# A change to a kernel

A Trainium2 kernel in raw Bass. Each change is traced through the code before it is run; then its result is given, and at the end why.

## The inputs

The reference program's inputs, by name, type and shape:

~~~text
x: float32 [625, 512]
src: int32 [10000]
dst: int32 [10000]
L0_gnn_W1: float32 [512, 512]
L0_gnn_b1: float32 [512]
L0_gnn_W2: float32 [512, 512]
L0_gnn_b2: float32 [512]
L0_ffn_gate_w: float32 [8, 512]
L0_ffn_gate_b: float32 [8]
L0_ffn_w1: float32 [8, 512, 2048]
L0_ffn_b1: float32 [8, 2048]
L0_ffn_w2: float32 [8, 2048, 512]
L0_ffn_b2: float32 [8, 512]
L1_gnn_W1: float32 [512, 512]
L1_gnn_b1: float32 [512]
L1_gnn_W2: float32 [512, 512]
L1_gnn_b2: float32 [512]
L1_ffn_gamma_norm: float32 [512]
L1_ffn_Wq_w: float32 [512, 16384]
L1_ffn_Wq_b: float32 [16384]
L1_ffn_Wkv_w: float32 [512, 2048]
L1_ffn_Wkv_b: float32 [2048]
L1_ffn_aw1_w: float32 [1024, 100]
L1_ffn_aw1_b: float32 [100]
L1_ffn_aw2_w: float32 [100, 100]
L1_ffn_aw2_b: float32 [100]
L1_ffn_wz_g1: float32 [16384]
L1_ffn_wz_w1: float32 [16384, 1024]
L1_ffn_wz_b1: float32 [1024]
L1_ffn_wz_g2: float32 [1024]
L1_ffn_wz_w2: float32 [1024, 512]
L1_ffn_wz_b2: float32 [512]
~~~

## The kernel

This version passes the check below. Parts that the changes do not touch are left out, as marked.

~~~python
import concourse.bass as bass
from concourse import mybir
from contextlib import ExitStack
STOP = None
class Queues:
    def __init__(self):
        self.items = {e: [] for e in ("pe", "v", "a", "g", "sp")}
        self.count = {e: 0 for e in self.items}
        self.signalled = {e: set() for e in self.items}
    def op(self, eng, fn, *waits):
        for w in flat(waits):
            self.items[eng].append(("wait", w))
            if w[0] != "dma":
                self.signalled[w[0]].add(w[1])
        n = self.count[eng]
        self.count[eng] += 1
        self.items[eng].append(("op", fn, n))
        return (eng, n)
    def last(self, eng):
        return (eng, self.count[eng] - 1) if self.count[eng] else None
    def play(self, eng, q, sems):
        value = {e: {n: k + 1 for k, n in enumerate(sorted(s))} for e, s in self.signalled.items()}
        seen = {}
        for item in self.items[eng]:
# ... lines 25 to 30 left out
            else:
                ins = item[1](q)
                if item[2] in self.signalled[eng]:
                    ins.then_inc(sems[eng], 1)
def flat(ws):
    out = []
    for w in ws:
        if w is None:
            continue
        if isinstance(w, list):
            out += flat(w)
        else:
            out.append(w)
    return out
class Chain:
    def __init__(self, Q, *start):
        self.Q, self.last = Q, list(start)
    def do(self, eng, fn, *waits):
        self.last = [self.Q.op(eng, fn, self.last, *waits)]
        return self.last[0]
    def v(self, fn, *w):
        return self.do("v", fn, *w)
    def a(self, fn, *w):
        return self.do("a", fn, *w)
    def g(self, fn, *w):
        return self.do("g", fn, *w)
    def pe(self, fn, *w):
        return self.do("pe", fn, *w)
def program(nc, I, out):
    f32, f32r, f16, i32 = mybir.dt.float32, mybir.dt.float32r, mybir.dt.float16, mybir.dt.int32
    ALU, ACT, AX = mybir.AluOpType, mybir.ActivationFunctionType, mybir.AxisListType
    Q = Queues()
    T5, P, D, NP = 5, 125, 512, 628
    HALF = NP // 2
    MAXN, EPS = 1.0 - 0.004, 1e-15
    NE, CAP, CS = 8, 93, 94
    BASE = 16512
    ctx = ExitStack()
    with ctx:
        def sem(name):
            return ctx.enter_context(nc.semaphore(name))
        place = {}
        def at(name, shape, dt, off):
            size = 4 if dt in (f32, f32r, i32) else 2
            n = size
            for k in shape[1:]:
                n *= k
            place[name] = off + (n + 31) // 32 * 32
            assert BASE + off + n <= nc.sbuf_usable_end, (name, off, n)
            return nc.alloc_sbuf_tensor_at(name, shape, dt, offset=BASE + off)
        def after(name):
            return place[name]
        PS = ctx.enter_context(nc.psum_tensor("PS", [128, 8, 512], f32))
        esem = {e: sem(f"e_{e}") for e in ("pe", "v", "a", "g")}
        X = at("X", [P, T5, D], f32, 0)
        ident = at("ident", [128, 128], f32, after("X"))
        ones = at("ones", [128, 128], f32, after("ident"))
        SM = at("SM", [128, 512], f32, after("ones"))
        bqT = at("bqT", [128, 128], f32, after("SM"))
        g1T = at("g1T", [128, 128], f32, after("bqT"))
        b1T = at("b1T", [128, 128], f32, after("g1T"))
# ... lines 92 to 94 left out
        CTO = after("hm")
        CT = at("CT", [P, T5, NP], f32, CTO)
        RAWO = after("CT")
        RAW = [at(f"RAW{k}", [128, 4, 512], f32, RAWO + 8192 * k) for k in range(8)]
        SCR = RAWO + 8 * 8192
        cols = [0]
        def sm(n):
            c = cols[0]
            cols[0] += n
            assert cols[0] <= 512
            return SM[0:P, c:c + n]
# ... lines 106 to 117 left out
        NFIRST = len(srcs)
# ... lines 119 to 134 left out
        loaded = {}
        def slot_of(n):
            return n % 8 if n < NFIRST else (n - NFIRST) % 4
        def fill():
            while state["next"] < len(srcs):
# ... lines 140 to 149 left out
                state["next"] += 1
        def chunk(n):
            return RAW[slot_of(n)], loaded[n]
        def release(n, *toks):
            slot_free[slot_of(n)] = flat(toks)
            fill()
        ndma = [0]
        def dma(dst, src, *waits, name=None):
            s = sem(f"s_d{ndma[0]}")
            ndma[0] += 1
            Q.op("sp", lambda q: q.dma_start(dst, src).then_inc(s, 16), *waits)
            return ("dma", s, 16, f"d{ndma[0]}")
        def row(name):
            return I[name].rearrange("(a n) -> a n", a=1)
        def barrier():
            toks = [Q.last(e) for e in ("pe", "v", "a", "g")]
            for e in ("pe", "v", "a", "g"):
                for w in flat(toks):
                    if w[0] != e or e != "pe":
                        Q.items[e].append(("wait", w))
                        Q.signalled[w[0]].add(w[1])
            return flat(toks)
        bank = [[] for _ in range(8)]
        def V(fn, *w):
            return Q.op("v", fn, *w)
        def A(fn, *w):
            return Q.op("a", fn, *w)
        def G(fn, *w):
            return Q.op("g", fn, *w)
        def mm(o, l, r, start, stop, *w, skip=False):
            if skip:
                return Q.op("pe", lambda q: q.matmul(o, l, r, start=start, stop=stop, skip_group_check=True), *w)
            return Q.op("pe", lambda q: q.matmul(o, l, r, start=start, stop=stop), *w)
        def tr(o, i, idn, *w):
            return Q.op("pe", lambda q: q.transpose(o, i, idn), *w)
        def tt(o, a, b, op):
            return lambda q: q.tensor_tensor(out=o, in0=a, in1=b, op=op)
        def ts(o, a, s1, s2, op0, op1=None):
            if op1 is None:
                return lambda q: q.tensor_scalar(o, a, s1, None, op0)
            return lambda q: q.tensor_scalar(o, a, s1, s2, op0, op1)
        def stt(o, a, s, b, op0, op1, acc=None):
            if acc is None:
                return lambda q: q.scalar_tensor_tensor(out=o, in0=a, scalar=s, in1=b, op0=op0, op1=op1)
            return lambda q: q.scalar_tensor_tensor(out=o, in0=a, scalar=s, in1=b, op0=op0, op1=op1, accum_out=acc)
        def act(o, i, f, bias=None, scale=None, acc=None):
            kw = {}
            if bias is not None:
                kw["bias"] = bias
            if scale is not None:
                kw["scale"] = scale
            if acc is not None:
                kw["accum_out"] = acc
            return lambda q: q.activation(o, i, f, **kw)
        def cp(o, i):
            return lambda q: q.tensor_copy(o, i)
        def rcp(o, i):
            return lambda q: q.reciprocal(o, i)
        def power(o, i, e):
            return lambda q: q.tensor_tensor(out=o, in0=i, in1=e, op=ALU.pow)
        A0 = SCR
        U = at("U", [P, T5, D], f32, A0)
        UT = at("UT", [128, 4, NP], f32, after("U"))
        WT1 = at("WT1", [128, 4, 512], f32, after("UT"))
        WT2 = at("WT2", [128, 4, 512], f32, after("WT1"))
        M = at("M", [P, T5, D], f32, after("WT2"))
        TT = at("TT", [P, T5, D], f32, after("M"))
        SQ = at("SQ", [128, 4, NP], f32, after("TT"))
        Y1 = at("Y1", [P, D], f32, after("SQ"))
        Y2 = at("Y2", [P, D], f32, after("Y1"))
        JA = at("JA", [128, NP], f32, after("Y2"))
        JV = at("JV", [128, NP], f32, after("JA"))
        NOH = 6
        OH = at("OH", [P, NOH, 2, 626], f16, after("JV"))
# ... lines 224 to 249 left out
        def sqrt_(c, o, i):
            n = i.shape[1]
            c.g(power(o, i, hp[0:i.shape[0], 0:n]), t_const)
        def layernorm(c, U):
            st = sm(30)
            mv = sm(10)
            rs = sm(5)
            for t in range(T5):
                c.v(lambda q, t=t: q.bn_stats(st[:, 6 * t:6 * t + 6], X[:, t, :]))
            for t in range(T5):
                c.v(lambda q, t=t: q.bn_aggr(mv[:, 2 * t:2 * t + 2], st[:, 6 * t:6 * t + 6]))
            c.v(ts(rs, mv[:, 1:10:2], 1e-5, None, ALU.add))
            c.g(power(rs, rs, hm[0:P, 0:5]), t_const)
            for t in range(T5):
                c.v(ts(U[:, t, :], X[:, t, :], mv[:, 2 * t:2 * t + 1], rs[:, t:t + 1], ALU.subtract, ALU.mult))
        def transpose_tokens(src, dst_evac, *w):
            toks = []
            for f in range(4):
                b0, b1 = 2 * f, 2 * f + 1
                for t in range(T5):
                    o = PS[:, b0, P * t:P * t + P] if t < 4 else PS[:, b1, 0:P]
                    tk = tr(o, src[:, t, 128 * f:128 * f + 128], ident[0:P, 0:P], t_id, bank[b0], bank[b1], *w)
                r = dst_evac(f, PS[:, b0, 0:500], PS[:, b1, 0:P], tk)
                bank[b0] = bank[b1] = flat([r])
                toks.append(r)
            return flat(toks)
        def evac_plain(dst):
            def go(f, pa, pb, tk):
                if f % 2:
                    return [A(act(dst[:, f, 0:500], pa, ACT.Copy), tk), A(act(dst[:, f, 500:625], pb, ACT.Copy), tk)]
                return [V(cp(dst[:, f, 0:500], pa), tk), V(cp(dst[:, f, 500:625], pb), tk)]
            return go
# ... lines 282 to 315 left out
        def bias_point(c, Y, d):
            ss, y2, y21 = sm(1), sm(1), sm(1)
            c.a(act(JA[0:P, 0:D], Y[:, :], ACT.Square, acc=ss), d)
            cc, _ = expmap_scale(c, ss, None)
            c.v(ts(Y[:, :], Y[:, :], cc, None, ALU.mult))
            c.a(act(JA[0:P, 0:D], Y[:, :], ACT.Square, acc=y2))
            c.v(ts(y21, y2, 1.0, None, ALU.add))
            return y2, y21
# ... lines 324 to 383 left out
        ch = Chain(Q)
        ch.last = [d_x]
# ... lines 386 to 391 left out
        def weight_T(n, WT, b0):
            W, d = chunk(n)
            toks = []
            for i in range(4):
                b = b0 + i
                for o in range(4):
                    tk = tr(PS[:, b, 128 * o:128 * o + 128], W[:, o, 128 * i:128 * i + 128], ident[:, :], t_id, d, bank[b])
                ev = V(cp(WT[:, i, :], PS[:, b, :]), tk) if i % 2 else A(act(WT[:, i, :], PS[:, b, :], ACT.Copy), tk)
                bank[b] = [ev]
                toks.append(ev)
            release(n, tk)
            return toks
        t_w1 = weight_T(0, WT1, 0)
        t_w2 = weight_T(1, WT2, 4)
        def token_matmul(src, W, b_of, *w):
            out_ = []
            for t in range(T5):
                b = b_of(t)
                for k in range(4):
                    tk = mm(PS[0:P, b, :], src[:, k, P * t:P * t + P], W[:, k, :], k == 0, k == 3, bank[b], *w)
                out_.append(tk)
            return out_
        mx = token_matmul(UT, WT1, lambda t: t, t_ut, t_w1)
        t_m = []
        for t in range(T5):
            t_m.append(A(act(M[:, t, :], PS[0:P, t, :], ACT.Copy), mx[t]))
            bank[t] = [t_m[-1]]
        for k, (dst, n) in enumerate(((bqT, 128), (g1T, 128), (b1T, 128), (miT, 20))):
            tk = tr(PS[:, 7, 128 * k:128 * k + n], vrow[0:n, k, :], ident[0:n, 0:n], t_id, d_v, bank[7])
        for k, (dst, n) in enumerate(((bqT, 128), (g1T, 128), (b1T, 128), (miT, 20))):
            t_vec = A(act(dst[:, 0:n], PS[:, 7, 128 * k:128 * k + n], ACT.Copy), tk)
        bank[7] = [t_vec]
        t_ef = [V(cp(edgf[:, 0, :], edgi[:, 0, :]), d_e1), V(cp(edgf[:, 1, :], edgi[:, 1, :]), d_e2)]
        ys1 = bias_point(ch, Y1, d_y1)
        ys2 = bias_point(ch, Y2, d_y2)
        S = sm(5)
# ... lines 428 to 430 left out
        for c in range(80):
            r = c % NOH
            t_s = V(ts(OH[:, r, 0, :], io16[:, :], edgf[:, 0, c:c + 1], None, ALU.is_equal), t_io, t_ef, oh_free[r])
            t_d = V(ts(OH[:, r, 1, :], io16[:, :], edgf[:, 1, c:c + 1], None, ALU.is_equal), t_io, t_ef, oh_free[r])
            for m in range(T5):
                l = OH[:, r, 0, P * m:P * m + P]
                b = 5 if m < 4 else 6
                o = 113 * m if m < 4 else 0
                mm(PS[0:P, m, :], l, OH[:, r, 1, 0:512], c == 0, c == 79, t_s, t_d, bank[m])
                tk = mm(PS[0:P, b, o:o + 113], l, OH[:, r, 1, 512:625], c == 0 and m in (0, 4), c == 79, bank[b], skip=True)
            oh_free[r] = [tk]
            if c >= 1 and c % 2 == 0:
                next(rows, None)
        for _ in rows:
            pass
        t_ct = [V(lambda q: q.memset(CT[:, :, 625:NP], 0.0))]
        for m in range(T5):
            b = 5 if m < 4 else 6
            o = 113 * m if m < 4 else 0
            e1 = A(act(CT[:, m, 0:512], PS[0:P, m, :], ACT.Copy), tk)
            e2 = V(cp(CT[:, m, 512:625], PS[0:P, b, o:o + 113]), tk)
            bank[m] = [e1]
            bank[b] = [e2]
            t_ct.append(V(tt(CT[:, m, P * m:P * m + P], CT[:, m, P * m:P * m + P], ident[0:P, 0:P], ALU.add), e1, e2, t_id))
        for m in range(T5):
            for k in range(T5):
                tk = mm(PS[0:P, 7, m:m + 1], CT[:, k, P * m:P * m + P], ones[0:P, 0:1], k == 0, k == 4, t_ct, t_const, bank[7])
        dis = SM[0:P, 507:512]
        ch.v(cp(dis, PS[0:P, 7, 0:5]), tk)
        bank[7] = list(ch.last)
        ch.g(power(dis, dis, hm[0:P, 0:5]))
        def scaled(c, S):
            c.v(tt(S, S, dis, ALU.mult))
            for t in range(T5):
                c.v(ts(TT[:, t, :], M[:, t, :], S[:, t:t + 1], None, ALU.mult))
            return list(c.last)
        def aggregate_T(src, *w):
            out_ = []
            for f in range(4):
                for h in range(2):
                    b = 2 * f + h
                    for k in range(T5):
                        tk = mm(PS[:, b, 0:HALF], src[:, k, 128 * f:128 * f + 128], CT[:, k, HALF * h:HALF * h + HALF],
                                k == 0, k == 4, bank[b], *w)
                out_.append(tk)
            return out_
        def pair(f):
            return PS[:, 2 * f:2 * f + 2, 0:HALF]
        def halves(ap):
            return ap.rearrange("p (h n) -> p h n", h=2)
# ... lines 481 to 484 left out
        for f in range(4):
            e1 = V(cp(halves(UT[:, f, :]), pair(f)), ag[f])
            e2 = A(act(halves(SQ[:, f, :]), halves(UT[:, f, :]), ACT.Square), e1)
            bank[2 * f] = bank[2 * f + 1] = [e1]
            t_u2.append(e1)
            t_sq.append(e2)
        for t in range(T5):
            for k in range(4):
                tk = mm(PS[0:P, 7, t:t + 1], SQ[:, k, P * t:P * t + P], ones[:, 0:1], k == 0, k == 3, t_sq, bank[7])
        mx = token_matmul(UT, WT2, lambda t: t, t_u2, t_w2)
        t_m = []
        for t in range(T5):
            t_m.append(A(act(M[:, t, :], PS[0:P, t, :], ACT.Copy), mx[t]))
            bank[t] = [t_m[-1]]
        ssu2, S2 = sm(5), sm(5)
        ch.v(cp(ssu2, PS[0:P, 7, 0:5]), tk)
        bank[7] = list(ch.last)
        ch.last += t_m
        for _ in gcn0_rows(ch, M, ssu2, dis, Y2, ys2, S2):
# ... lines 504 to 507 left out
        for t in range(T5):
            for k in range(T5):
                tk = mm(PS[0:P, t, :], CT[:, k, P * t:P * t + P], TT[:, k, :], k == 0, k == 4, bank[t], t_T)
            t_ag.append(tk)
        for t in range(T5):
            ch.a(act(JA[0:P, 0:D], PS[0:P, t, :], ACT.Square, acc=ss3[:, t:t + 1]), t_ag[t])
        c3, _ = expmap_scale(ch, ss3, dis)
        for t in range(T5):
            ch.v(stt(X[:, t, :], PS[0:P, t, :], c3[:, t:t + 1], X[:, t, :], ALU.mult, ALU.add))
            bank[t] = list(ch.last)
        def finish():
            s = sem("s_out")
            Q.op("sp", lambda q: q.dma_start(out.rearrange("(t p) d -> p t d", p=P), X[:, :, :]).then_inc(s, 16), ch.last)
            Q.items["sp"].append(("wait", ("dma", s, 16, "out")))
            for k in range(8):
                Q.items["sp"].append(("wait", ("dma", s_raw[k], slot_count[k], f"raw{k}")))
        def moe():
            bt = barrier()
            cols[0] = 0
            U = at("mU", [P, T5, D], f32, SCR)
            XFH = at("XFH", [P, T5, D], f32r, after("mU"))
            XFL = at("XFL", [P, T5, D], f32r, after("XFH"))
            UT = at("mUT", [128, 4, NP], f32, after("XFL"))
            gw = at("gw", [8, D], f32, after("mUT"))
            gwT = at("gwT", [128, 4, 8], f32, after("gw"))
            gb = at("gb", [P, 8], f32, after("gwT"))
            LG = at("LG", [P, T5, 8], f32, after("gb"))
            WM = at("WM", [P, T5, 8], f32, after("LG"))
            WSP = at("WSP", [P, T5, 8, 2], f32r, after("WM"))
            c4 = at("c4", [P, 2, T5, 64], f32, after("WSP"))
            LT8 = at("LT8", [P, 64], f32, after("c4"))
            WMT = at("WMT", [8, 625], f32, after("LT8"))
            SEL = at("SEL", [8, 8, P], f32, after("WMT"))
            BIGM = at("BIGM", [P, 625], f32, after("SEL"))
            io94 = at("io94", [P, CS], f32, after("BIGM"))
            WB = at("WB", [P, 625], f32, after("io94"))
            JU = at("JU", [P, 625], f32, after("WB"))
            PO = at("PO", [P, T5, CS], f32r, after("JU"))
            PT = at("PT", [CS, 2, 625], f32r, after("PO"))
            XG = at("XG", [128, 2, 4 * CS], f32, after("PT"))
            GE = at("GE", [128, 16, CS], f32, after("XG"))
            B2 = at("B2", [CS, 2, D], f32, after("GE"))
            OT = at("OT", [CS, D], f32, after("B2"))
            OS = at("OS", [CS, 2, D], f32r, after("OT"))
            OSL = at("OSL", [CS, 2, D], f32r, after("OS"))
            d_gw = dma(gw[:, :], I["L0_ffn_gate_w"], bt)
            d_gb = dma(gb[:, :], row("L0_ffn_gate_b").broadcast_to([P, 8]), bt)
            cg = Chain(Q)
            cg.g(lambda q: q.memset(LT8[:, :], 1.0))
            cg.g(lambda q: q.affine_select(out=LT8[:, :].rearrange("p (a b) -> p a b", a=8), in_=LT8[:, :].rearrange("p (a b) -> p a b", a=8),
                                           compare_op=ALU.is_gt, fill=0.0, base=0, pattern=[[1, 8], [-1, 8]], channel_multiplier=0))
            cg.g(lambda q: q.memset(SEL[:, :, :], 0.0))
            cg.g(lambda q: q.affine_select(out=SEL[:, :, :], in_=SEL[:, :, :], compare_op=ALU.not_equal, fill=1.0, base=0,
                                           pattern=[[-1, 8], [0, P]], channel_multiplier=1))
            cg.g(lambda q: q.memset(BIGM[:, :], 1.0))
            cg.g(lambda q: q.affine_select(out=BIGM[:, 500:625], in_=BIGM[:, 500:625], compare_op=ALU.is_gt, fill=0.0, base=0,
                                           pattern=[[-1, P]], channel_multiplier=1))
            cg.g(lambda q: q.iota(io94[:, :], pattern=[[1, CS]], base=0, channel_multiplier=0, allow_small_or_imprecise_dtypes=True))
            t_c = cg.g(lambda q: q.memset(io94[:, CAP:CS], -1.0))
            layernorm(ch, U)
            t_U = list(ch.last)
            for t in range(T5):
                hi = A(act(XFH[:, t, :], U[:, t, :], ACT.Copy), t_U)
                t_xf = G(tt(XFL[:, t, :], U[:, t, :], XFH[:, t, :].bitcast(f32), ALU.subtract), hi)
            t_ut = transpose_tokens(U, evac_plain(UT), t_U)
            for k in range(4):
                tk = tr(PS[:, 7, 8 * k:8 * k + 8], gw[:, 128 * k:128 * k + 128], ident[0:8, 0:8], d_gw, bank[7])
            t_g = V(cp(gwT[:, :, :], PS[:, 7, 0:32].rearrange("p (a b) -> p a b", a=4)), tk)
            bank[7] = [t_g]
            for t in range(T5):
                for k in range(4):
                    tk = mm(PS[0:P, 6, 8 * t:8 * t + 8], UT[:, k, P * t:P * t + P], gwT[:, k, :], k == 0, k == 3, t_ut, t_g, bank[6])
            ch.v(tt(LG[:, :, :], PS[0:P, 6, 0:40].rearrange("p (t e) -> p t e", t=T5), gb[:, :].unsqueeze(1).broadcast_to([P, T5, 8]), ALU.add), tk, d_gb)
            bank[6] = list(ch.last)
            m5, s5 = sm(5), sm(5)
            def b8(ap):
                return ap.unsqueeze(2).broadcast_to([P, T5, 8])
            ch.v(lambda q: q.tensor_reduce(out=m5, in_=LG[:, :, :], axis=AX.X, op=ALU.max))
            ch.v(tt(LG[:, :, :], LG[:, :, :], b8(m5), ALU.subtract))
            ch.a(act(LG[:, :, :], LG[:, :, :], ACT.Exp))
            ch.v(lambda q: q.tensor_reduce(out=s5, in_=LG[:, :, :], axis=AX.X, op=ALU.add))
            ch.v(rcp(s5, s5))
            ch.v(tt(LG[:, :, :], LG[:, :, :], b8(s5), ALU.mult))
            for t in range(T5):
                a_ = LG[:, t, :].unsqueeze(1).broadcast_to([P, 8, 8])
                b_ = LG[:, t, :].unsqueeze(2).broadcast_to([P, 8, 8])
                g4 = c4[:, 0, t, :].rearrange("p (a b) -> p a b", a=8)
                e4 = c4[:, 1, t, :].rearrange("p (a b) -> p a b", a=8)
                ch.v(tt(g4, a_, b_, ALU.is_gt))
                ch.v(tt(e4, a_, b_, ALU.is_equal))
                ch.v(tt(c4[:, 1, t, :], c4[:, 1, t, :], LT8[:, :], ALU.mult), t_c)
            ch.v(tt(c4[:, 0, :, :], c4[:, 0, :, :], c4[:, 1, :, :], ALU.add))
            R8 = sm(40)
            r8 = R8.rearrange("p (t e) -> p t e", t=T5)
            ch.v(lambda q: q.tensor_reduce(out=r8, in_=c4[:, 0, :, :].rearrange("p t (a b) -> p t a b", a=8), axis=AX.X, op=ALU.add))
            ch.v(ts(R8, R8, 2.0, None, ALU.is_lt))
            ch.v(tt(LG[:, :, :], LG[:, :, :], r8, ALU.mult))
            ch.v(ts(R8, R8, -1.0, None, ALU.add))
            ch.v(tt(WM[:, :, :], LG[:, :, :], r8, ALU.add))
            ch.v(cp(WSP[:, :, :, 0], LG[:, :, :]))
            ch.v(tt(WSP[:, :, :, 1], LG[:, :, :], WSP[:, :, :, 0].bitcast(f32), ALU.subtract))
            t_wsp = list(ch.last)
            for t in range(T5):
                o = PS[0:8, 4, P * t:P * t + P] if t < 4 else PS[0:8, 5, 0:P]
                tk = tr(o, WM[:, t, :], ident[0:P, 0:P], ch.last, bank[4], bank[5])
            ch.v(cp(WMT[:, 0:500], PS[0:8, 4, 0:500]), tk)
            t_wmt = [ch.v(cp(WMT[:, 500:625], PS[0:8, 5, 0:P]))]
            bank[4] = bank[5] = t_wmt
            st = {"po": [], "pt": [[], []], "xg": [[], []], "wb": [], "rank": None, "b2": [[], []], "os": [[], []]}
            rk = [SM[0:P, 100 + 10 * k:110 + 10 * k] for k in range(2)]
            sw = [SM[0:CS, 130 + 4 * k:134 + 4 * k] for k in range(2)]
            def rank(e):
                k = e % 2
                for (b, lo, hi) in ((4, 0, 512), (5, 512, 625)):
                    tk = mm(PS[0:P, b, 0:hi - lo], SEL[:, e, :], WMT[:, lo:hi], True, True, t_wmt, t_c, bank[b])
                e1 = A(act(WB[:, 0:512], PS[0:P, 4, :], ACT.Copy), tk, st["wb"])
                e2 = A(act(WB[:, 512:625], PS[0:P, 5, 0:113], ACT.Copy), tk)
                bank[4], bank[5] = [e1], [e2]
                c = Chain(Q)
                for t in range(T5):
                    n = P * (t + 1)
                    c.v(lambda q, t=t: q.tensor_scalar(JU[:, :], WB[:, :], WM[:, t, e:e + 1], None, ALU.is_gt, ALU.add, accum_out=rk[k][:, t:t + 1]), e1, e2)
                    c.v(stt(JU[:, 0:n], WB[:, 0:n], WM[:, t, e:e + 1], BIGM[:, 500 - P * t:625], ALU.is_equal, ALU.mult, acc=rk[k][:, 5 + t:6 + t]))
                st["wb"] = list(c.last)
                c.v(tt(rk[k][:, 0:5], rk[k][:, 0:5], rk[k][:, 5:10], ALU.add))
                for t in range(T5):
                    c.v(ts(PO[:, t, :], io94[:, :], rk[k][:, t:t + 1], None, ALU.is_equal), st["po"] if t == 0 else None)
                st["rank"] = list(c.last)
            def dispatch(e):
                k = e % 2
                for t in range(T5):
                    o = PS[0:CS, 4, P * t:P * t + P] if t < 4 else PS[0:CS, 5, 0:P]
                    tk = tr(o, PO[:, t, :].bitcast(f32), ident[0:P, 0:P], st["rank"], bank[4], bank[5])
                e1 = A(act(PT[:, k, 0:500], PS[0:CS, 4, 0:500], ACT.Copy), tk, st["pt"][k])
                e2 = A(act(PT[:, k, 500:625], PS[0:CS, 5, 0:P], ACT.Copy), tk)
                bank[4], bank[5] = [e1], [e2]
                for t in range(T5):
                    tk = mm(PS[0:CS, 7, 0:2], PO[:, t, :], WSP[:, t, e, :], t == 0, t == 4, t_wsp, bank[7])
                a1 = V(cp(sw[k][:, 0:2], PS[0:CS, 7, 0:2]), tk)
                a2 = V(tt(sw[k][:, 2:3], sw[k][:, 0:1], sw[k][:, 1:2], ALU.add), a1)
                bank[7] = [a1]
                for f in range(4):
                    for t in range(T5):
                        for i, xf in enumerate((XFH, XFL)):
                            tk = mm(PS[:, 6, CS * f:CS * f + CS], xf[:, t, 128 * f:128 * f + 128], PO[:, t, :],
                                    t == 0 and i == 0, t == 4 and i == 1, t_xf, bank[6])
                e3 = V(cp(XG[:, k, :], PS[:, 6, 0:4 * CS]), tk, st["xg"][k])
                bank[6] = [e3]
                st["po"] = [tk]
                return {"xg": [e3], "pt": [e1, e2], "sw": [a2]}
            def load_b2(e):
                return dma(B2[:, e % 2, :], I["L0_ffn_b2"][e:e + 1, :].broadcast_to([CS, D]), bt, st["b2"][e % 2])
            n0 = 2
            rank(0)
            now = dispatch(0)
            d_b2 = load_b2(0)
            ge_free = []
            for e in range(NE):
                k = e % 2
                t_ge = []
                for c in range(4):
                    W, d = chunk(n0 + 8 * e + c)
                    b = c % 2
                    for j in range(4):
                        for kk in range(4):
                            tk = mm(PS[:, b, CS * j:CS * j + CS], W[:, kk, 128 * j:128 * j + 128], XG[:, k, CS * kk:CS * kk + CS],
                                    kk == 0, kk == 3, d, now["xg"], bank[b])
                    release(n0 + 8 * e + c, tk)
                    for j in range(4):
                        jj = 4 * c + j
                        g = A(act(GE[:, jj, :], PS[:, b, CS * j:CS * j + CS], ACT.Gelu, bias=b1T[:, 16 * e + jj:16 * e + jj + 1]), tk, ge_free, t_vec)
                    bank[b] = [g]
                    t_ge.append(g)
                st["xg"][k] = [tk]
                if e + 1 < NE:
                    rank(e + 1)
                    d_b2n = load_b2(e + 1)
                for c in range(4):
                    W, d = chunk(n0 + 8 * e + 4 + c)
                    for kk in range(4):
                        tk = mm(PS[0:CS, 2, :], GE[:, 4 * c + kk, :], W[:, kk, :], c == 0 and kk == 0, c == 3 and kk == 3, d, t_ge[c], bank[2])
                    release(n0 + 8 * e + 4 + c, tk)
                ge_free = [tk]
                o1 = V(tt(OT[:, :], PS[0:CS, 2, :], B2[:, k, :], ALU.add), tk, d_b2)
                bank[2] = [o1]
                st["b2"][k] = [o1]
                o2 = V(ts(OT[:, :], OT[:, :], sw[k][:, 2:3], None, ALU.mult), o1, now["sw"])
                o3 = V(cp(OS[:, k, :], OT[:, :]), o2, st["os"][k])
                o4 = V(tt(OSL[:, k, :], OT[:, :], OS[:, k, :].bitcast(f32), ALU.subtract), o3)
                this = now
                if e + 1 < NE:
                    now = dispatch(e + 1)
                    d_b2 = d_b2n
                for t in range(T5):
                    b = 3 if t % 2 else 2
                    mm(PS[0:P, b, :], PT[:, k, P * t:P * t + P], OS[:, k, :], True, False, o3, this["pt"], bank[b])
                    tk = mm(PS[0:P, b, :], PT[:, k, P * t:P * t + P], OSL[:, k, :], False, True, o4)
                    xo = V(tt(X[:, t, :], X[:, t, :], PS[0:P, b, :], ALU.add), tk)
                    bank[b] = [xo]
                st["os"][k] = st["pt"][k] = [tk]
            ch.last = [xo]
        def gnn1():
            bt = barrier()
            cols[0] = 0
            U = at("gU", [P, T5, D], f32, SCR)
            TT = at("gT", [P, T5, D], f32, after("gU"))
            UT = at("gUT", [128, 4, NP], f32, after("gT"))
            BB = at("gB", [P, 2, D], f32, after("gUT"))
            d_b = [dma(BB[:, k, :], row(f"L1_gnn_b{k + 1}").broadcast_to([P, D]), bt) for k in range(2)]
            n0 = 2 + 64
            layernorm(ch, U)
            for t in range(T5):
                ch.v(ts(TT[:, t, :], U[:, t, :], dis[:, t:t + 1], None, ALU.mult))
            t_T = list(ch.last)
            for k in range(2):
                ag = aggregate_T(TT, t_T)
                t_u = []
                for f in range(4):
                    e1 = V(cp(halves(UT[:, f, :]), pair(f)), ag[f]) if f % 2 else A(act(halves(UT[:, f, :]), pair(f), ACT.Copy), ag[f])
                    bank[2 * f] = bank[2 * f + 1] = [e1]
                    t_u.append(e1)
                W, d = chunk(n0 + k)
                mx = token_matmul(UT, W, lambda t: t, t_u, d)
                release(n0 + k, mx[-1])
                for t in range(T5):
                    v1 = V(stt(U[:, t, :], PS[0:P, t, :], dis[:, t:t + 1], BB[:, k, :], ALU.mult, ALU.add), mx[t], d_b[k])
                    bank[t] = [v1]
                    if k == 0:
                        v2 = V(ts(TT[:, t, :], U[:, t, :], 0.0, dis[:, t:t + 1], ALU.max, ALU.mult), v1)
                    else:
                        v2 = V(tt(X[:, t, :], X[:, t, :], U[:, t, :], ALU.add), v1)
                    t_T = [v2]
            ch.last = [v2]
        def ffn1():
            bt = barrier()
            cols[0] = 0
            L, NG, NH = 100, 8, 128
            SC = 1.0 / 128 ** 0.5
            KCH = at("KCH", [128, NG, L], f32r, CTO)
            KCL = at("KCL", [128, NG, L], f32r, after("KCH"))
            QH = at("QH", [128, NP], f32r, after("KCL"))
            QL = at("QL", [128, NP], f32r, after("QH"))
            assert after("QL") <= RAWO
            WS = [[at(f"WS{k}{p}", [128, 2048], f32r, SCR + 8192 * (2 * k + p)) for p in range(2)] for k in range(4)]
            XO = SCR + 65536
            XH = at("XH", [128, 4, NP], f32r, XO)
            XL = at("XL", [128, 4, NP], f32r, after("XH"))
            VO = after("XL")
            VCH = at("VCH", [L, 1024], f32r, VO)
            VCL = at("VCL", [L, 1024], f32r, after("VCH"))
            ATH = at("ATH", [L, NP], f32r, after("VCL"))
            ATL = at("ATL", [L, NP], f32r, after("ATH"))
            ZO = after("ATL")
            ZH = at("ZH", [128, 4, NP], f32r, ZO)
            ZL = at("ZL", [128, 4, NP], f32r, after("ZH"))
            ACC = at("ACC", [128, 8, NP], f32, RAWO + 4 * 8192)
            ZS = at("ZS", [128, NP], f32, after("ACC"))
            ZQ = at("ZQ", [128, NP], f32, after("ZS"))
            EE = [at(f"EE{k}", [P, T5, L], f32, after("ZQ") + 2016 * k) for k in range(2)]
            assert after("EE1") <= SCR
            KK = at("KK", [P, T5, 1024], f32, SCR)
            VV = at("VV", [P, T5, 1024], f32, after("KK"))
            KT = at("KT", [128, 8, NP], f32, after("VV"))
            KB = at("KB", [P, 1024], f32, after("VV"))
            VB = at("VB", [P, 1024], f32, after("KB"))
            assert after("KT") <= XO
            XF = at("XF", [128, 4, NP], f32, VO)
            JF = at("JF", [P, D], f32, after("XF"))
# ... lines 776 to 779 left out
            U = at("fU", [P, T5, D], f32, ZO)
            U1 = at("U1", [L, 625], f32, after("fU"))
            WX = at("WX", [L, 625], f32, after("U1"))
            aw1 = at("aw1", [128, 8, L], f32, after("WX"))
            assert after("aw1") <= after("ZL")
            d_kb = dma(KB[:, :], row("L1_ffn_Wkv_b")[:, 0:1024].broadcast_to([P, 1024]), bt)
            d_vb = dma(VB[:, :], row("L1_ffn_Wkv_b")[:, 1024:2048].broadcast_to([P, 1024]), bt)
            d_a1 = dma(aw1[:, :, :], I["L1_ffn_aw1_w"].rearrange("(k p) l -> p k l", p=128), bt)
            d_a = [dma(aw2[:, :], I["L1_ffn_aw2_w"], bt),
                   dma(a2b[:, :], row("L1_ffn_aw2_b").broadcast_to([P, L]), bt),
                   dma(acol[:, 0:1], I["L1_ffn_aw1_b"].rearrange("(p a) -> p a", a=1), bt),
                   dma(acol[:, 1:2], I["L1_ffn_aw2_b"].rearrange("(p a) -> p a", a=1), bt)]
            layernorm(ch, U)
            ss = sm(5)
            for t in range(T5):
                ch.a(act(JF[:, :], U[:, t, :], ACT.Square, acc=ss[:, t:t + 1]))
            sqrt_(ch, ss, ss)
            ch.v(ts(ss, ss, 1e-12, None, ALU.max))
            ch.v(rcp(ss, ss))
            ch.v(ts(ss, ss, float(D) ** 0.5, None, ALU.mult))
            for t in range(T5):
                ch.v(ts(U[:, t, :], U[:, t, :], ss[:, t:t + 1], None, ALU.mult))
            t_pad = V(lambda q: q.memset(XF[:, :, 625:NP], 0.0))
            def evac_x(f, pa, pb, tk):
                g = miT[:, f:f + 1]
                a1 = V(ts(XF[:, f, 0:500], pa, g, None, ALU.mult), tk, t_vec)
                a2 = V(ts(XF[:, f, 500:625], pb, g, None, ALU.mult), tk)
                h = A(act(XH[:, f, :], XF[:, f, :], ACT.Copy), a1, a2, t_pad)
                G(tt(XL[:, f, :], XF[:, f, :], XH[:, f, :].bitcast(f32), ALU.subtract), h)
                return [a1, a2]
            t_xf = transpose_tokens(U, evac_x, ch.last)
            t_xs = [Q.last("a"), Q.last("g")]
            n0 = NFIRST - 4
            t_kv = []
            for cb in range(4):
                W, d = chunk(n0 + cb)
                dst, bias = (KK, KB) if cb < 2 else (VV, VB)
                lo = 512 * (cb % 2)
                for t in range(T5):
                    b = (5 * cb + t) % 8
                    for k in range(4):
                        tk = mm(PS[0:P, b, :], XF[:, k, P * t:P * t + P], W[:, k, :], k == 0, k == 3, bank[b], t_xf, d)
                    v1 = V(tt(dst[:, t, lo:lo + 512], PS[0:P, b, :], bias[:, lo:lo + 512], ALU.add), tk, d_kb, d_vb)
                    bank[b] = [v1]
                    t_kv.append(v1)
                release(n0 + cb, tk)
            t_kvmm = tk
            t_k = t_kv[9]
            t_v = t_kv[-1]
            t_kt = []
            for j in range(8):
                b0 = 2 * (j % 4)
                for t in range(T5):
                    o = PS[:, b0, P * t:P * t + P] if t < 4 else PS[:, b0 + 1, 0:P]
                    tk = tr(o, KK[:, t, 128 * j:128 * j + 128], ident[0:P, 0:P], t_k, bank[b0], bank[b0 + 1])
                if j % 2:
                    e = [A(act(KT[:, j, 0:500], PS[:, b0, 0:500], ACT.Copy), tk, t_v), A(act(KT[:, j, 500:625], PS[:, b0 + 1, 0:P], ACT.Copy), tk)]
# ... lines 837 to 865 left out
            def bl(ap):
                return ap.unsqueeze(2).broadcast_to([P, T5, L])
# ... lines 868 to 901 left out
            def piece(kind, b, k):
                n = order[(kind, b)]
                R, d = chunk(n)
                s = b % 2 if kind in (0, 2) else 2 + b % 2
                src = R[:, k, :]
                hi, lo = [WS[s][p][:, 512 * k:512 * k + 512] for p in range(2)]
                a = A(act(hi, src, ACT.Copy), d, ws_free[s])
                g = G(tt(lo, src, hi.bitcast(f32), ALU.subtract), a)
                ws_ready.setdefault((kind, b), []).append(g)
                if k == 3:
                    release(n, a, g)
            for k in range(4):
                piece(0, 0, k)
            def pv(ap):
                return ap.rearrange("p (h n) -> p h n", h=2)
# ... lines 917 to 1009 left out
            OB = at("OB", [P, D], f32, CTO)
            OT = at("OT1", [P, 2, D], f32, after("OB"))
            assert after("OT1") <= after("KCL")
            RZ = at("RZ", [128, NP], f32, after("KCL"))
            RY = at("RY", [128, NP], f32, after("RZ"))
# ... lines 1015 to 1032 left out
            def hidden(m):
                v1 = V(tt(ACC[:, m, :], ACC[:, m, :], RZ[:, :], ALU.mult), t_rz, t_acc[(m, 0)], t_acc[(m, 1)])
                t_hid[m] = A(act(ACC[:, m, :], ACC[:, m, :], ACT.Silu, bias=miT[:, 4 + m:5 + m]), v1)
# ... lines 1036 to 1113 left out
        def _(q):
            Q.play("sp", q, esem)
        @block.gpsimd
        def _(q):
            Q.play("g", q, esem)
        @block.scalar
        def _(q):
            Q.play("a", q, esem)
        @block.vector
        def _(q):
            Q.play("v", q, esem)
        @block.tensor
        def _(q):
            Q.play("pe", q, esem)
_INS = ['x', 'src', 'dst', 'L0_gnn_W1', 'L0_gnn_b1', 'L0_gnn_W2', 'L0_gnn_b2', 'L0_ffn_gate_w', 'L0_ffn_gate_b',
# ... lines 1129 to 1132 left out
def kernel(**inputs):
# ... lines 1134 to 1139 left out
    for name in _INS:
        a = _np.ascontiguousarray(inputs[name])
        arrays[f"in_{name}"] = a
        aps[name] = nc.dram_tensor(f"in_{name}", a.shape, _mybir.dt.from_np(a.dtype), kind="ExternalInput").ap()
    out = nc.dram_tensor("out_0", (625, 512), _mybir.dt.float32, kind="ExternalOutput").ap()
# ... lines 1145 to 1148 left out
~~~

## The check

Each version is built for the chip and then run in the instruction-level simulator with its race detector on. The run must end, and the outputs must be finite and agree with the reference within bounds. A version can fail by a data race, a semaphore race, a deadlock, NaN or inf, wrong values, a read of memory that it has not written, or a refusal by the build. The simulator fills memory that was never written with NaN and refuses most reads of bytes that still belong to an earlier tile.

## Change 1, to the kernel above

~~~diff
--- before.py
+++ after.py
@@ -525,12 +525,12 @@
             bt = barrier()
             cols[0] = 0
             U = at("mU", [P, T5, D], f32, SCR)
-            XFH = at("XFH", [P, T5, D], f32r, after("mU"))
+            UT = at("mUT", [128, 4, NP], f32, after("mU"))
+            HW = [at(f"HW{k}", [128, 2048], f32r, SCR + 8192 * k) for k in range(4)]
+            LW = [at(f"LW{k}", [128, 2048], f32r, RAWO + 8192 * k) for k in range(8)]
+            XFH = at("XFH", [P, T5, D], f32r, after("HW3"))
             XFL = at("XFL", [P, T5, D], f32r, after("XFH"))
-            UT = at("mUT", [128, 4, NP], f32, after("XFL"))
-            gw = at("gw", [8, D], f32, after("mUT"))
-            gwT = at("gwT", [128, 4, 8], f32, after("gw"))
-            gb = at("gb", [P, 8], f32, after("gwT"))
+            gb = at("gb", [P, 8], f32, after("XFL"))
             LG = at("LG", [P, T5, 8], f32, after("gb"))
             WM = at("WM", [P, T5, 8], f32, after("LG"))
             WSP = at("WSP", [P, T5, 8, 2], f32r, after("WM"))
@@ -544,12 +544,18 @@
             JU = at("JU", [P, 625], f32, after("WB"))
             PO = at("PO", [P, T5, CS], f32r, after("JU"))
             PT = at("PT", [CS, 2, 625], f32r, after("PO"))
-            XG = at("XG", [128, 2, 4 * CS], f32, after("PT"))
-            GE = at("GE", [128, 16, CS], f32, after("XG"))
-            B2 = at("B2", [CS, 2, D], f32, after("GE"))
+            XGH = at("XGH", [128, 2, 4 * CS], f32r, after("PT"))
+            XGL = at("XGL", [128, 2, 4 * CS], f32r, after("XGH"))
+            HS = at("HS", [CS, 2, D], f32, after("XGL"))
+            GT = at("GT", [128, 2, 4 * CS], f32, after("HS"))
+            GEH = at("GEH", [128, 16, CS], f32r, after("GT"))
+            GEL = at("GEL", [128, 16, CS], f32r, after("GEH"))
+            B2 = at("B2", [CS, 2, D], f32, after("GEL"))
             OT = at("OT", [CS, D], f32, after("B2"))
             OS = at("OS", [CS, 2, D], f32r, after("OT"))
             OSL = at("OSL", [CS, 2, D], f32r, after("OS"))
+            gw = at("gw", [8, D], f32, after("OT"))
+            gwT = at("gwT", [128, 4, 8], f32, after("gw"))
             d_gw = dma(gw[:, :], I["L0_ffn_gate_w"], bt)
             d_gb = dma(gb[:, :], row("L0_ffn_gate_b").broadcast_to([P, 8]), bt)
             cg = Chain(Q)
@@ -616,23 +622,48 @@
             st = {"po": [], "pt": [[], []], "xg": [[], []], "wb": [], "rank": None, "b2": [[], []], "os": [[], []]}
             rk = [SM[0:P, 100 + 10 * k:110 + 10 * k] for k in range(2)]
             sw = [SM[0:CS, 130 + 4 * k:134 + 4 * k] for k in range(2)]
-            def rank(e):
-                k = e % 2
+            n0 = 2
+            t_gate = [Q.last("v"), Q.last("pe")]
+            w_free, w_ready = [t_gate] * 4, {}
+            def weights(m):
+                if m >= 8 * NE:
+                    return
+                R, d = chunk(n0 + m)
+                raw = R[:, :, :].rearrange("p a b -> p (a b)")
+                hi, lo = HW[m % 4], LW[slot_of(n0 + m)]
+                w_ready[m] = []
+                for h in range(2):
+                    c = slice(1024 * h, 1024 * h + 1024)
+                    a = A(act(hi[:, c], raw[:, c], ACT.Copy), d, w_free[m % 4])
+                    eng = G if h else V
+                    w_ready[m].append(eng(tt(lo[:, c], raw[:, c], hi[:, c].bitcast(f32), ALU.subtract), a))
+            def used(m, tk):
+                w_free[m % 4] = [tk]
+                release(n0 + m, tk)
+            def parts(m, kk):
+                c = slice(512 * kk, 512 * kk + 512)
+                hi, lo = HW[m % 4][:, c], LW[slot_of(n0 + m)][:, c]
+                return ((0, hi), (1, hi), (0, lo))
+            def rank_row(e):
                 for (b, lo, hi) in ((4, 0, 512), (5, 512, 625)):
                     tk = mm(PS[0:P, b, 0:hi - lo], SEL[:, e, :], WMT[:, lo:hi], True, True, t_wmt, t_c, bank[b])
                 e1 = A(act(WB[:, 0:512], PS[0:P, 4, :], ACT.Copy), tk, st["wb"])
                 e2 = A(act(WB[:, 512:625], PS[0:P, 5, 0:113], ACT.Copy), tk)
                 bank[4], bank[5] = [e1], [e2]
-                c = Chain(Q)
-                for t in range(T5):
+                st["row"] = [e1, e2]
+            def rank_tiles(e, ts_):
+                k = e % 2
+                for t in ts_:
                     n = P * (t + 1)
-                    c.v(lambda q, t=t: q.tensor_scalar(JU[:, :], WB[:, :], WM[:, t, e:e + 1], None, ALU.is_gt, ALU.add, accum_out=rk[k][:, t:t + 1]), e1, e2)
-                    c.v(stt(JU[:, 0:n], WB[:, 0:n], WM[:, t, e:e + 1], BIGM[:, 500 - P * t:625], ALU.is_equal, ALU.mult, acc=rk[k][:, 5 + t:6 + t]))
-                st["wb"] = list(c.last)
-                c.v(tt(rk[k][:, 0:5], rk[k][:, 0:5], rk[k][:, 5:10], ALU.add))
-                for t in range(T5):
-                    c.v(ts(PO[:, t, :], io94[:, :], rk[k][:, t:t + 1], None, ALU.is_equal), st["po"] if t == 0 else None)
-                st["rank"] = list(c.last)
+                    a = V(lambda q, t=t: q.tensor_scalar(JU[:, :], WB[:, :], WM[:, t, e:e + 1], None, ALU.is_gt, ALU.add, accum_out=rk[k][:, t:t + 1]),
+                          st["row"], st.get("ju"))
+                    st["ju"] = V(stt(JU[:, 0:n], WB[:, 0:n], WM[:, t, e:e + 1], BIGM[:, 500 - P * t:625], ALU.is_equal, ALU.mult, acc=rk[k][:, 5 + t:6 + t]), a)
+            def rank_end(e):
+                k = e % 2
+                st["wb"] = [st["ju"]]
+                r = V(tt(rk[k][:, 0:5], rk[k][:, 0:5], rk[k][:, 5:10], ALU.add), st["ju"])
+                for t in range(T5):
+                    st["rank"] = V(ts(PO[:, t, :], io94[:, :], rk[k][:, t:t + 1], None, ALU.is_equal), r, st["po"])
             def dispatch(e):
                 k = e % 2
                 for t in range(T5):
@@ -651,61 +682,117 @@
                         for i, xf in enumerate((XFH, XFL)):
                             tk = mm(PS[:, 6, CS * f:CS * f + CS], xf[:, t, 128 * f:128 * f + 128], PO[:, t, :],
                                     t == 0 and i == 0, t == 4 and i == 1, t_xf, bank[6])
-                e3 = V(cp(XG[:, k, :], PS[:, 6, 0:4 * CS]), tk, st["xg"][k])
-                bank[6] = [e3]
+                e3 = A(act(XGH[:, k, :], PS[:, 6, 0:4 * CS], ACT.Copy), tk, st["xg"][k])
+                e4 = V(tt(XGL[:, k, :], PS[:, 6, 0:4 * CS], XGH[:, k, :].bitcast(f32), ALU.subtract), e3)
+                bank[6] = [e4]
                 st["po"] = [tk]
-                return {"xg": [e3], "pt": [e1, e2], "sw": [a2]}
+                return {"xg": [e3, e4], "pt": [e1, e2], "sw": [a2]}
             def load_b2(e):
                 return dma(B2[:, e % 2, :], I["L0_ffn_b2"][e:e + 1, :].broadcast_to([CS, D]), bt, st["b2"][e % 2])
-            n0 = 2
-            rank(0)
-            now = dispatch(0)
-            d_b2 = load_b2(0)
-            ge_free = []
-            for e in range(NE):
+            t_hs, t_ge, hs_free, gt_free, ge_free, t_x = {}, {}, [[], []], [[], []], [[]], [[]]
+            def up(e, c, now):
+                m = 8 * e + c
+                b = c % 2
+                n = 0
+                for kk in range(4):
+                    for (x, w) in parts(m, kk):
+                        xg = (XGH, XGL)[x][:, e % 2, CS * kk:CS * kk + CS]
+                        tk = mm(PS[0:CS, b, :], xg, w, n == 0, n == 11, w_ready[m], now["xg"], bank[b])
+                        n += 1
+                used(m, tk)
+                st["xg"][e % 2] = [tk]
+                t_hs[c] = A(act(HS[:, b, :], PS[0:CS, b, :], ACT.Copy), tk, hs_free[b])
+                bank[b] = [t_hs[c]]
+            def gelu(e, c):
+                b = 6 + c % 2
+                for j in range(4):
+                    tk = tr(PS[:, b, CS * j:CS * j + CS], HS[:, c % 2, 128 * j:128 * j + 128], ident[0:CS, 0:CS], t_hs[c], bank[b])
+                hs_free[c % 2] = [tk]
+                for j in range(4):
+                    jj = 16 * e + 4 * c + j
+                    g = A(act(GT[:, c % 2, CS * j:CS * j + CS], PS[:, b, CS * j:CS * j + CS], ACT.Gelu, bias=b1T[:, jj:jj + 1]), tk, gt_free[c % 2], t_vec)
+                bank[b] = [g]
+                gt = GT[:, c % 2, :].rearrange("p (a b) -> p a b", a=4)
+                hi, lo = GEH[:, 4 * c:4 * c + 4, :], GEL[:, 4 * c:4 * c + 4, :]
+                v1 = V(cp(hi, gt), g, ge_free[0])
+                v2 = V(tt(lo, gt, hi.bitcast(f32), ALU.subtract), v1)
+                gt_free[c % 2] = [v2]
+                t_ge[c] = [v1, v2]
+            def down(e, c):
+                m = 8 * e + 4 + c
+                for kk in range(4):
+                    for n, (x, w) in enumerate(parts(m, kk)):
+                        tk = mm(PS[0:CS, 2, :], (GEH, GEL)[x][:, 4 * c + kk, :], w, c == 0 and kk == 0 and n == 0,
+                                c == 3 and kk == 3 and n == 2, w_ready[m], t_ge[c], bank[2])
+                used(m, tk)
+                ge_free[0] = [tk]
+                return tk
+            def scale(e, tk, now, d_b2):
                 k = e % 2
-                t_ge = []
-                for c in range(4):
-                    W, d = chunk(n0 + 8 * e + c)
-                    b = c % 2
-                    for j in range(4):
-                        for kk in range(4):
-                            tk = mm(PS[:, b, CS * j:CS * j + CS], W[:, kk, 128 * j:128 * j + 128], XG[:, k, CS * kk:CS * kk + CS],
-                                    kk == 0, kk == 3, d, now["xg"], bank[b])
-                    release(n0 + 8 * e + c, tk)
-                    for j in range(4):
-                        jj = 4 * c + j
-                        g = A(act(GE[:, jj, :], PS[:, b, CS * j:CS * j + CS], ACT.Gelu, bias=b1T[:, 16 * e + jj:16 * e + jj + 1]), tk, ge_free, t_vec)
-                    bank[b] = [g]
-                    t_ge.append(g)
-                st["xg"][k] = [tk]
-                if e + 1 < NE:
-                    rank(e + 1)
-                    d_b2n = load_b2(e + 1)
-                for c in range(4):
-                    W, d = chunk(n0 + 8 * e + 4 + c)
-                    for kk in range(4):
-                        tk = mm(PS[0:CS, 2, :], GE[:, 4 * c + kk, :], W[:, kk, :], c == 0 and kk == 0, c == 3 and kk == 3, d, t_ge[c], bank[2])
-                    release(n0 + 8 * e + 4 + c, tk)
-                ge_free = [tk]
-                o1 = V(tt(OT[:, :], PS[0:CS, 2, :], B2[:, k, :], ALU.add), tk, d_b2)
+                o1 = V(tt(OT[:, :], PS[0:CS, 2, :], B2[:, k, :], ALU.add), tk, d_b2, st.get("osl"))
                 bank[2] = [o1]
                 st["b2"][k] = [o1]
-                o2 = V(ts(OT[:, :], OT[:, :], sw[k][:, 2:3], None, ALU.mult), o1, now["sw"])
-                o3 = V(cp(OS[:, k, :], OT[:, :]), o2, st["os"][k])
-                o4 = V(tt(OSL[:, k, :], OT[:, :], OS[:, k, :].bitcast(f32), ALU.subtract), o3)
-                this = now
-                if e + 1 < NE:
-                    now = dispatch(e + 1)
-                    d_b2 = d_b2n
-                for t in range(T5):
-                    b = 3 if t % 2 else 2
-                    mm(PS[0:P, b, :], PT[:, k, P * t:P * t + P], OS[:, k, :], True, False, o3, this["pt"], bank[b])
-                    tk = mm(PS[0:P, b, :], PT[:, k, P * t:P * t + P], OSL[:, k, :], False, True, o4)
-                    xo = V(tt(X[:, t, :], X[:, t, :], PS[0:P, b, :], ALU.add), tk)
-                    bank[b] = [xo]
+                o2 = A(act(OS[:, k, :], OT[:, :], ACT.Copy, scale=sw[k][:, 2:3]), o1, now["sw"], st["os"][k])
+                st["osl"] = V(stt(OSL[:, k, :], OT[:, :], sw[k][:, 2:3], OS[:, k, :].bitcast(f32), ALU.mult, ALU.subtract), o2)
+                return o2, st["osl"]
+            def combine(e, now, o):
+                k = e % 2
+                for t in range(T5):
+                    b = 3 + t
+                    mm(PS[0:P, b, :], PT[:, k, P * t:P * t + P], OS[:, k, :], True, False, o[0], now["pt"], bank[b])
+                    tk = mm(PS[0:P, b, :], PT[:, k, P * t:P * t + P], OSL[:, k, :], False, True, o[1])
+                    t_x[0] = V(tt(X[:, t, :], X[:, t, :], PS[0:P, b, :], ALU.add), tk, t_x[0])
+                    bank[b] = [t_x[0]]
                 st["os"][k] = st["pt"][k] = [tk]
-            ch.last = [xo]
+            rank_row(0)
+            rank_tiles(0, range(T5))
+            rank_end(0)
+            weights(0)
+            weights(1)
+            now = dispatch(0)
+            weights(2)
+            d_b2 = load_b2(0)
+            done = None
+            for e in range(NE):
+                more = e + 1 < NE
+                n = 8 * e
+                up(e, 0, now)
+                if done:
+                    combine(*done)
+                weights(n + 3)
+                up(e, 1, now)
+                gelu(e, 0)
+                weights(n + 4)
+                if more:
+                    rank_row(e + 1)
+                    d_b2n = load_b2(e + 1)
+                up(e, 2, now)
+                gelu(e, 1)
+                weights(n + 5)
+                if more:
+                    rank_tiles(e + 1, (0, 1))
+                up(e, 3, now)
+                gelu(e, 2)
+                weights(n + 6)
+                if more:
+                    rank_tiles(e + 1, (2, 3))
+                down(e, 0)
+                gelu(e, 3)
+                weights(n + 7)
+                if more:
+                    rank_tiles(e + 1, (4,))
+                    rank_end(e + 1)
+                down(e, 1)
+                weights(n + 8)
+                nxt = dispatch(e + 1) if more else None
+                down(e, 2)
+                weights(n + 9)
+                tk = down(e, 3)
+                done = (e, now, scale(e, tk, now, d_b2))
+                weights(n + 10)
+                now, d_b2 = nxt, d_b2n
+            combine(*done)
+            ch.last = [t_x[0]]
         def gnn1():
             bt = barrier()
             cols[0] = 0
~~~

### Trace

**Step 1. The hunks.**
- Layout A: `UT` moves to after `mU`. `HW0..3` cover SCR to SCR+32768, over `mU` and `mUT`. `LW0..7` cover the RAW slots. `XFH` follows `HW3`.
- Layout B: `XG` becomes `XGH`/`XGL`, and `GE` becomes `GEH`/`GEL`. `HS` and `GT` are new. `gw` and `gwT` are placed over `OS`.
- Helpers: `t_gate`, `weights`, `used` and `parts` are new. `rank` splits into `rank_row`, `rank_tiles` and `rank_end`.
- `dispatch`: e3 moves to ScalarE and e4 is added on VectorE; bank 6 is freed by e4.
- Expert loop: `up` (banks 0, 1), `gelu` (6, 7), `down` (2), `scale`, `combine` (3 to 7), with a new interleaving.

**Step 2. Space, in bytes past SCR.** HW ends at 32768, `XFH`/`XFL` at 53248, `gb` at 53280, `LG`, `WM`, `WSP` at 53920, `c4` at 56480, `LT8` at 56736, `WMT` at 59264, `SEL` at 63264, `BIGM` at 65792, `io94` at 66176, `WB` and `JU` at 71232, `PO` at 73120, `PT` at 78144, `XGH`/`XGL` at 84160, `HS` at 88256, `GT` at 91264, `GEH`/`GEL` at 103296, `B2` at 107392, `OT` at 109440, `OS` at 113536 and `OSL` at 117632. The untouched `ffn1` reaches 65536 + 20096 (`XH`, `XL`) + 8192 (`VCH`, `VCL`) + 5056 (`ATH`, `ATL`) + 20096 (`ZH`, `ZL`) = 118976. The new layout ends lower, so the assertion in `at` holds.

**Step 3. Who still uses the bytes of HW0 and HW1 at the first write?** `mU` is 5·512·4 = 10240 bytes, so HW0 (0 to 8192) covers tiles 0 to 3 of `U`. HW1 (8192 to 16384) covers tile 4 and part of `UT`. Before this change XFH, XFL and mUT followed `mU`, and nothing was written over it during the phase.

Readers of `U`:
- ScalarE: `hi = A(act(XFH[:, t, :], U[:, t, :], ACT.Copy), t_U)`.
- GpSimd: `t_xf = G(tt(XFL[:, t, :], U[:, t, :], XFH[:, t, :].bitcast(f32), ALU.subtract), hi)`.
- TensorE: the transposes into `UT`.

The new writer is `a = A(act(hi[:, c], raw[:, c], ACT.Copy), d, w_free[m % 4])`, with `w_free` starting as `t_gate = [Q.last("v"), Q.last("pe")]`. GpSimd is not in that list.

**Step 4. Is the GpSimd read covered transitively?** At `t_gate` the last VectorE op is the copy to `WMT[:, 500:625]`, and the last TensorE op is a transpose of `WM`. Their ancestors:
- The `WM` chain waits on `t_c`, the last op of `cg`. That op and the layernorm `power` both come before the five XFL ops on GpSimd, so neither covers them.
- The logits wait on `t_ut`, `t_g` and `d_gb`. `t_ut` holds ScalarE and VectorE evacuations of transposes that wait on `t_U`, not on `t_xf`. `d_gw` and `d_gb` wait only on `bt`.
- ScalarE precedes the XFL ops (it produces `hi`); no ScalarE op waits for them.

`t_xf` is named only by the matmuls in `dispatch`. The order is `rank_row(0)`, `rank_tiles(0, ...)`, `rank_end(0)`, `weights(0)`, `weights(1)`, `now = dispatch(0)`. The rank ops wait on `t_wmt`, `t_c`, banks, their own rank matmuls and ScalarE or VectorE tokens. Both weight calls therefore precede the first wait on `t_xf`, and that wait sits on TensorE.

**Step 5. Can `d` supply the missing edge?** `weights(0)` takes chunk 2 and `weights(1)` chunk 3, in slots 2 and 3 of the first fill of eight (NFIRST is above 8, since it ends past chunk 67). The body of `fill` is left out. Those chunks are in the initial set, and no token of this phase has been given to `release` before them. The DMA thus gives no edge from an XFL op.

**Step 6. Bytes in conflict.** `weights(0)`, h=0, writes partitions 0 to 127, bytes 0 to 4096: `U` tiles 0 and 1. h=1 writes tiles 2 and 3. `weights(1)`, h=0, writes tile 4. GpSimd reads all five tiles over partitions 0 to 124. The Trainium skill's architecture page says engines run their own streams and synchronize only through semaphores. The long gate chain probably lets GpSimd finish first in time, but no semaphore requires it. This is an unordered read and write.

**Step 7. Does `UT` have the same hole?** Its last reader is a gate matmul on TensorE. The later `WM` transposes follow the VectorE chain that waited on its `tk`, and `t_gate` names TensorE. That access is closed.

**Step 8. `gw`/`gwT` under `OS`.** `gw` fills OS row k=0 and `gwT` the first 128 bytes of k=1. Their last uses feed the logits. The first `OS` write follows `o1`, which is later on VectorE and waits on expert matmuls. It is ordered.

**Step 9. In-place split.** `LW[slot]` has the raw bytes of its chunk. `lo = raw - hi` is elementwise with the same step and the two halves are disjoint, written by VectorE and GpSimd. Each waits on `a`, which waits on `d`. The refill waits on the last matmul, which waited on both halves through `w_ready[m]`. No old high part is lost either: `weights(4)` waits on the last matmul of `up(0,0)`, and `weights(n+10)` needs m = n+6, used by `down(e,2)` already.

**Step 10. Slots and deadlock.** First trip: `weights(3)` finds HW3 free by `t_gate`. Middle trip e=3, n=24: `weights(27)` waits on m = 23 (chunk 25), used by `down(2,3)`. Last trip e=7: `weights(64)` and above return at once. Every wait names an op issued earlier, so no cycle is visible.

**Step 11. PSUM.** `up` fills 512 columns, one bank, with 12 matmuls and start at n=0. `gelu` writes 376 columns to bank 6 or 7 and waits on `bank[b]`. `combine` takes banks 3 to 7 with `bank[b]`. `dispatch` e3 and e4 both read bank 6, but e4 waits on e3, so no collision arises. GpSimd touches no PSUM.

**Step 12. Double buffers.** `GEH` chunks of expert e wait on `ge_free[0]`, the previous expert's final down matmul; when `gelu(e,3)` sees `down(e,0)` instead, that is later on the same in-order matmul stream. `HS`, `GT`, `PT`, `OS` and `B2` each have their freeing token. The products hi·hi, lo·hi and hi·lo keep precision. Operands are f32r on both sides.

**Step 13. Weighing.** The arithmetic, space, banks and slots appear sound. The one open hole is the overlay of HW0/HW1 on `mU` with a gate that omits GpSimd. It exists on every schedule as a missing order, and a race detector should report it at the first weight conversion.

Verdict before the run: it fails with a data race (chance of passing: 15 in 100).

### Result

The version failed with a data race.

~~~text
RaceCondition: Single-core race (core 0)
WRITE(HW0_86) without proper synchronization with prior op READ(mU_84) which is Pool instruction #32, but this WRITE is only synchronized with Pool instructions through #31.
Prior Instruction I-676 :  PL TensorTensor wait:S[e_a]>=74 out=[dt.float32r@XFL_99_set:[[2560, 125], [1, 512]]] in=[dt.float32@mU_84_set:[[2560, 125], [1, 512]], dt.float32@XFH_98_set:[[2560, 125], [1, 512]]] op=AluOpType.subtract 
Current Instruction I-2201 : ACT Activation wait:S[e_v]>=464 out=[dt.float32r@HW0_86_set:[[2048, 128], [1, 1024]]] in=[dt.float32@RAW2_62_set:[[2048, 128], [1, 1024]], 0, 1, 0] func=ActivationFunctionType.Copy  update:S[e_a]++1
~~~

## Trying a fix

Steps 3 to 6 found this fault. Pool #32, I-676, is an `XFL` subtraction reading `mU`; I-2201 is the ScalarE copy of `RAW2` into `HW0`, ordered only after Pool #31. `t_gate` must also name `t_xf`, the last of the five reads, before any HW tile is written.

~~~diff
--- before.py
+++ after.py
@@ -624,5 +624,5 @@
             sw = [SM[0:CS, 130 + 4 * k:134 + 4 * k] for k in range(2)]
             n0 = 2
-            t_gate = [Q.last("v"), Q.last("pe")]
+            t_gate = [Q.last("v"), Q.last("pe"), t_xf]
             w_free, w_ready = [t_gate] * 4, {}
             def weights(m):
~~~

The first write of each HW tile takes `t_gate`, so all four now follow the last `XFL` subtraction, and through its wait on `hi` the ScalarE reads too. The token is issued well before `weights(0)` and depends on no weight conversion, so it adds no cycle and no bytes. The remaining risk is a second fault in the new expert loop, hidden so far; its buffers, banks and slots recount as ordered. Chance of passing: 82 in 100.

The patched version passed the check.

The run confirms that `t_xf` in `t_gate` closes the race and that the rest of the change passes with it; the patched version was not run on a chip. It cures the fault. It gives up only the overlap of the first weight conversions with the last XFL subtractions. The forecast's recount of slots rests in part on the left-out body of `fill`. The printed lines show no other place to mend.

## Why change 1 failed

The deciding rule comes from the message and from the Trainium skill's architecture overview: engines are ordered only through semaphores. Before the change, separate bytes protected these reads, so no wait was needed. Each Q7 core takes its instructions in order, so the completed last subtraction covers the four before it. A chip has no order here either: a late Pool read would take weights for tokens and corrupt `XFL`; how often that would happen is not run.

The trace in hindsight. The forecast before the first run was right. Steps 3 to 6 decided it, and they hold. The recounted sums hold too: layout end 117632 against 118976 for `ffn1`, `U` of 10240 bytes, and h=0 covering tiles 0 and 1. Step 5 rested partly on the left-out body of `fill`; the message now settles that the DMA gave no edge. The words "probably lets GpSimd finish first in time" in step 6 are a guess, not run. The patched version settles, for the simulator, the doubts on space, banks, slots, deadlock and precision in steps 2 and 8 to 12.

To carry over. When a new buffer is laid over an old one, list every engine or DMA that reads or writes the old bytes and check that the first new write to those bytes is ordered, directly or through other waits, after each one's last access; "last op" tokens of two engines do not cover a third unless one of those ops is itself ordered after the third's last access.
